# A change to a kernel

A Trainium2 kernel in Tile for eight cores. Each change is traced through the code before it is run; then its result is given, and at the end why.

## The inputs

From the reference program:

~~~python
kernel_name = 'mk_adaln_d2_jaxref_r8_6ee58f'
~~~

The reference program's inputs, by name, type and shape, before any split over the cores:

~~~text
L0_attn_x_bld: bfloat16 [32, 256, 128]
L0_attn_Wq: bfloat16 [128, 16, 64]
L0_attn_Wkv_down: bfloat16 [128, 32]
L0_attn_Wk_up: bfloat16 [32, 16, 64]
L0_attn_Wv_up: bfloat16 [32, 16, 64]
L0_attn_Wout: bfloat16 [16, 64, 128]
L0_ffn_sg_w: bfloat16 [256, 128]
L0_ffn_su_w: bfloat16 [256, 128]
L0_ffn_sd_w: bfloat16 [128, 256]
L0_ffn_router_w: bfloat16 [8, 128]
L0_ffn_routing_bias: bfloat16 [8]
L0_ffn_wg: bfloat16 [8, 256, 128]
L0_ffn_wu: bfloat16 [8, 256, 128]
L0_ffn_wd: bfloat16 [8, 128, 256]
L0_c: bfloat16 [32, 128]
L0_wmod: bfloat16 [128, 768]
L1_attn_W_z: bfloat16 [128, 128]
L1_attn_W_params: bfloat16 [96, 128]
L1_attn_conv_w: bfloat16 [128, 1, 4]
L1_attn_W_dt: bfloat16 [128, 64]
L1_attn_b_dt: bfloat16 [128]
L1_attn_A_log: bfloat16 [128, 16]
L1_attn_D: bfloat16 [128]
L1_attn_W_out: bfloat16 [128, 128]
L1_ffn_W_r: bfloat16 [128, 128]
L1_ffn_W_k: bfloat16 [128, 128]
L1_ffn_W_v: bfloat16 [128, 128]
L1_ffn_mu_r: bfloat16 [128]
L1_ffn_mu_k: bfloat16 [128]
L1_c: bfloat16 [32, 128]
L1_wmod: bfloat16 [128, 768]
~~~

## The kernel

This version passes the check below.

~~~python
import numpy as np
import concourse.bass as bass
import concourse.tile as tile
from concourse import mybir
F32, F16, BF16 = mybir.dt.float32, mybir.dt.float16, mybir.dt.bfloat16
AF = mybir.ActivationFunctionType
ALU = mybir.AluOpType
AX = mybir.AxisListType
NB = 4
T = 256
NT = NB * T
ALL = [list(range(8))]
def input_shard_spec():
    b = ("core_a", "core_b", "hbm")
    return {
        "L0_attn_x_bld": (b, None, None),
        "L0_c": (b, None),
        "L1_c": (b, None),
    }
def kernel(tc, ins, outs):
    nc = tc.nc
    ins = {k: v[:] for k, v in ins.items()}
    out = outs[0][:]
    V, S, G, PE, SP = nc.vector, nc.scalar, nc.gpsimd, nc.tensor, nc.sync
    with tc.tile_pool(name="const", bufs=1) as cp, \
         tc.tile_pool(name="work", bufs=2) as wp, \
         tc.tile_pool(name="ps1", bufs=2, space=bass.MemoryType.PSUM) as p1, \
         tc.tile_pool(name="ps2", bufs=2, space=bass.MemoryType.PSUM) as p2, \
         tc.tile_pool(name="psa", bufs=2, space=bass.MemoryType.PSUM) as pa, \
         tc.tile_pool(name="dram", bufs=1, space=bass.MemoryType.DRAM) as dp:
        def ps1(dt=F32):
            return p1.tile([128, 512 if dt == F32 else 1024], dt, name="ps1", tag="ps1")
        def ps2(dt=F32):
            return p2.tile([128, 2, 512 if dt == F32 else 1024], dt, name="ps2", tag="ps2")
        def psa(dt=F32):
            return pa.tile([128, 512], dt, name="psa", tag="psa")
        def ct(shape, dt, name):
            return cp.tile(shape, dt, name=name)
        cT = ct([128, 8], BF16, "cT")
        xb = ct([128, 8, 128], BF16, "xb")
        xsrc = ins["L0_attn_x_bld"].rearrange("b (p t) d -> p b (t d)", t=2)
        xv = xb[:].rearrange("p (b t) d -> p b (t d)", t=2)
        with nc.allow_non_contiguous_dma(reason="tiny"):
            S.dma_start(out=cT[:, 0:4], in_=ins["L0_c"].rearrange("b d -> d b"))
            S.dma_start(out=cT[:, 4:8], in_=ins["L1_c"].rearrange("b d -> d b"))
        S.dma_start(out=xv[:, 0:2], in_=xsrc[:, 0:2])
        tc.keep_in_program_order(S.preload_act_table_set("natural_log_exp_and_others"))
        wkvd = ct([128, 32], BF16, "wkvd")
        wmod = [ct([128, 768], BF16, "wmod0"), ct([128, 768], BF16, "wmod1")]
        G.dma_start(out=wmod[0][:], in_=ins["L0_wmod"])
        G.dma_start(out=wmod[1][:], in_=ins["L1_wmod"])
        wout = ct([128, 8, 128], BF16, "wout")
        G.dma_start(out=wout[:], in_=ins["L0_attn_Wout"].rearrange("(g two) k o -> (two k) g o", two=2))
        def tr(name, src, shape):
            t = ct(shape, BF16, name)
            SP.dma_start_transpose(out=t[:], in_=src)
            return t
        wkT = tr("wkT", ins["L0_attn_Wk_up"].rearrange("c h k -> c (h k)"), [128, 8, 32])
        wqT = tr("wqT", ins["L0_attn_Wq"].rearrange("d h k -> d (h k)"), [128, 8, 128])
        SP.dma_start(out=wkvd[:], in_=ins["L0_attn_Wkv_down"])
        SP.dma_start(out=xv[:, 2:4], in_=xsrc[:, 2:4])
        wvT = tr("wvT", ins["L0_attn_Wv_up"].rearrange("c h k -> c (h k)"), [128, 8, 32])
        rwT = ct([128, 8], BF16, "rwT")
        rbias = ct([128, 8], BF16, "rbias")
        cw = ct([128, 4], BF16, "cw")
        wdt = ct([128, 64], BF16, "wdt")
        vecs = ct([128, 4], BF16, "vecs")
        alog = ct([128, 16], BF16, "alog")
        sgT = tr("sgT", ins["L0_ffn_sg_w"], [128, 256])
        suT = tr("suT", ins["L0_ffn_su_w"], [128, 256])
        sdT = tr("sdT", ins["L0_ffn_sd_w"], [128, 2, 128])
        with nc.allow_non_contiguous_dma(reason="tiny"):
            SP.dma_start(out=rwT[:], in_=ins["L0_ffn_router_w"].rearrange("e d -> d e"))
            SP.dma_start(out=rbias[:], in_=ins["L0_ffn_routing_bias"].partition_broadcast(128))
        wgT = tr("wgT", ins["L0_ffn_wg"].rearrange("e i h -> (e i) h"), [128, 2048])
        wuT = tr("wuT", ins["L0_ffn_wu"].rearrange("e i h -> (e i) h"), [128, 2048])
        wdT = tr("wdT", ins["L0_ffn_wd"].rearrange("e h i -> (e h) i"), [128, 2, 1024])
        with nc.allow_non_contiguous_dma(reason="tiny"):
            SP.dma_start(out=cw[:], in_=ins["L1_attn_conv_w"].rearrange("e o k -> e (o k)"))
            SP.dma_start(out=wdt[:], in_=ins["L1_attn_W_dt"])
            SP.dma_start(out=alog[:], in_=ins["L1_attn_A_log"])
            for i, k in enumerate(("L1_attn_b_dt", "L1_attn_D", "L1_ffn_mu_r", "L1_ffn_mu_k")):
                SP.dma_start(out=vecs[:, i:i + 1], in_=ins[k].rearrange("(d o) -> d o", o=1))
        wzT = tr("wzT", ins["L1_attn_W_z"], [128, 128])
        wpT = tr("wpT", ins["L1_attn_W_params"], [128, 96])
        woT = tr("woT", ins["L1_attn_W_out"], [128, 128])
        wrT = tr("wrT", ins["L1_ffn_W_r"], [128, 128])
        wkkT = tr("wkkT", ins["L1_ffn_W_k"], [128, 128])
        wvvT = tr("wvvT", ins["L1_ffn_W_v"], [128, 128])
        idf = ct([128, 128], F32, "idf")
        V.memset(idf[:], 0.0)
        G.affine_select(out=idf[:], in_=idf[:], compare_op=ALU.not_equal, fill=1.0, base=0,
                        pattern=[[-1, 128]], channel_multiplier=1)
        idh = ct([128, 128], F16, "idh")
        V.memset(idh[:], 0.0)
        G.affine_select(out=idh[:], in_=idh[:], compare_op=ALU.not_equal, fill=1.0, base=0,
                        pattern=[[-1, 128]], channel_multiplier=1)
        ones32 = ct([128, 32], BF16, "ones32")
        V.memset(ones32[:], 1.0)
        mhalf = ct([128, 4], F32, "mhalf")
        V.memset(mhalf[:], -0.5)
        cf = ct([128, 8], F32, "cf")
        V.tensor_copy(out=cf[:], in_=cT[:])
        th = ct([128, 8], F32, "th")
        S.activation(out=th[:], in_=cf[:], func=AF.Exp, scale=-1.0)
        sc = ct([128, 8], F32, "sc")
        V.tensor_scalar_add(out=th[:], in0=th[:], scalar1=1.0)
        V.reciprocal(out=th[:], in_=th[:])
        V.tensor_tensor(out=sc[:], in0=cf[:], in1=th[:], op=ALU.mult)
        sc3 = ct([128, 2, 3, 4], BF16, "sc3")
        scv = sc[:].rearrange("p (l b) -> p l b", l=2)
        for k in range(3):
            V.tensor_copy(out=sc3[:, :, k, :], in_=scv)
            if k < 2:
                V.tensor_tensor(out=scv, in0=scv, in1=sc3[:, :, k, :], op=ALU.subtract)
        mod = ct([128, 2, 6, 4], F32, "mod")
        pm = ps1()
        for l in range(2):
            for j in range(6):
                o = (l * 6 + j) * 12
                PE.matmul(pm[:, o:o + 12], lhsT=wmod[l][:, j * 128:(j + 1) * 128],
                          rhs=sc3[:, l].rearrange("p k b -> p (k b)"), start=True, stop=True)
        V.reduce_sum(out=mod[:].rearrange("p l j b -> p (l j) b"), in_=pm[:, 0:144].rearrange("p (lj k b) -> p lj b k", k=3, b=4), axis=AX.X)
        modv = mod[:].rearrange("p l (h j) b -> p j (l h) b", j=3)
        V.tensor_scalar_add(out=modv[:, 1], in0=modv[:, 1], scalar1=1.0)
        sg = ct([128, 4, 4], F32, "sg")
        V.tensor_scalar(out=sg[:], in0=modv[:, 2], scalar1=0.0, scalar2=2.0, op0=ALU.is_ge, op1=ALU.mult)
        V.tensor_scalar_add(out=sg[:], in0=sg[:], scalar1=-1.0)
        V.tensor_tensor(out=modv[:, 2], in0=modv[:, 2], in1=sg[:], op=ALU.mult)
        V.tensor_scalar_max(out=modv[:, 2], in0=modv[:, 2], scalar1=0.25)
        V.tensor_tensor(out=modv[:, 2], in0=modv[:, 2], in1=sg[:], op=ALU.mult)
        gate = ct([128, 4, 4, 128], F32, "gate")
        gm = ct([128, 4, 4], F32, "gm")
        gscr = dp.tile([4, 4, 128], F32, name="gscr")
        V.tensor_copy(out=gm[:], in_=modv[:, 2])
        V.tensor_scalar_mul(out=gm[:, 3], in0=gm[:, 3], scalar1=0.5)
        with nc.allow_non_contiguous_dma(reason="tiny"):
            SP.dma_start(out=gscr[:].rearrange("g b d -> d (g b)"), in_=gm[:].rearrange("p g b -> p (g b)"))
        for gi in range(4):
            SP.dma_start(out=gate[:, gi], in_=gscr[gi].partition_broadcast(128))
        wqk = ct([128, 4, 128], F16, "wqk")
        pq = ps2()
        for s_ in range(16):
            g, r = s_ // 4, s_ % 4
            o, j = 64 * (g // 2), (g % 2) * 4 + r
            PE.matmul(pq[:, g // 2, (s_ % 8) * 32:(s_ % 8) * 32 + 32], lhsT=wqT[o:o + 64, j, :], rhs=wkT[o:o + 64, j, :],
                      start=True, stop=True)
        S.mul(out=wqk[:].rearrange("p (a g) m -> p a (g m)", a=2), in_=pq[:, :, 0:256], mul=0.125)
        wkv4 = ct([128, 4, 32], BF16, "wkv4")
        V.tensor_copy(out=wkv4[:], in_=wkvd[:].unsqueeze(1).broadcast_to([128, 4, 32]))
        w2 = ct([128, 4, 128], F16, "w2")
        def make_w2():
            pw = ps2()
            for s_ in range(16):
                g, r = s_ // 4, s_ % 4
                o, j = 64 * (g // 2), (g % 2) * 4 + r
                PE.matmul(pw[32 * r:32 * r + 32, g // 2, (g % 2) * 128:(g % 2) * 128 + 128], lhsT=wvT[o:o + 64, j, :], rhs=wout[o:o + 64, j, :],
                          start=True, stop=True)
            S.copy(out=w2[:].rearrange("p (a g) m -> p a (g m)", a=2), in_=pw[:, :, 0:256])
        x = ct([128, 8, 128], F32, "x")
        einv = ct([128, 4, 8], F32, "einv")
        V.memset(einv[:], float(np.exp(-1.0)))
        epst = ct([128, 1], F32, "epst")
        V.memset(epst[:], 1e-5)
        def ln(gr, src, dt=F16, act=False, ps=ps1):
            mv = wp.tile([128, 4, 2], F32, name="mv", tag="mv")
            for t in range(4):
                st = wp.tile([128, 6], F32, name="st", tag="st", bufs=4)
                V.bn_stats(out=st[:], in_=src[:, 4 * gr + t, :])
                V.bn_aggr(out=mv[:, t, :], in_=st[:])
            rs = wp.tile([128, 4], F32, name="rs", tag="rs")
            if act:
                S.activation(out=rs[:], in_=mv[:, :, 1], func=AF.Ln, bias=epst[:, 0:1])
                S.activation(out=rs[:], in_=rs[:], func=AF.Exp, scale=-0.5)
            else:
                G.tensor_scalar(out=rs[:], in0=mv[:, :, 1], scalar1=1e-5, scalar2=None, op0=ALU.add)
                G.tensor_tensor(out=rs[:], in0=rs[:], in1=mhalf[:], op=ALU.pow)
            xn = wp.tile([128, 4, 128], dt, name="xn", tag="xn" + str(dt), bufs=1 if dt == F32 else 2)
            pt = ps(dt)
            for t in range(4):
                V.tensor_scalar(out=xn[:, t, :], in0=src[:, 4 * gr + t, :], scalar1=mv[:, t, 0:1],
                                scalar2=rs[:, t:t + 1], op0=ALU.subtract, op1=ALU.mult)
                PE.transpose(out=pt[:, t * 128:(t + 1) * 128], in_=xn[:, t, :],
                             identity=(idf if dt == F32 else idh)[:])
            return pt[:, 0:512]
        def nat(ap):
            return ap.rearrange("d (p t) -> d t p", t=2)
        def tp(ap):
            return ap.rearrange("d (t p) -> d t p", t=2)
        def resid(gr, gi, ps, src):
            tmp = wp.tile([128, 2, 2, 128], F32, name="tmp", tag="tmp", bufs=1)
            xs = x[:, 4 * gr:4 * gr + 4, :].rearrange("p (b t) d -> p b t d", t=2)
            V.tensor_tensor(out=tmp[:], in0=ps.rearrange("p (b t d) -> p b t d", b=2, t=2),
                            in1=gate[:, gi, 2 * gr:2 * gr + 2].unsqueeze(2).broadcast_to([128, 2, 2, 128]), op=ALU.mult)
            V.tensor_tensor(out=x[:, 4 * gr:4 * gr + 4, :], in0=src[:, 4 * gr:4 * gr + 4, :],
                            in1=tmp[:].rearrange("p b t d -> p (b t) d"), op=ALU.add)
        h1 = ct([128, NT], F16, "h1")
        qT = ct([128, 4, NT], F16, "qT")
        latT = ct([128, NT], F16, "latT")
        lat = ct([128, 8, 32], F16, "lat")
        zT = ct([128, 4, NT], F16, "zT")
        def qk(gr):
            pt = ln(gr, xb, act=True)
            for b in (2 * gr, 2 * gr + 1):
                c0 = b * T
                if gr:
                    V.tensor_scalar(out=nat(h1[:, c0:c0 + T]), in0=tp(pt[:, (b % 2) * T:(b % 2) * T + T]), scalar1=mod[:, 0, 1, b:b + 1],
                                    scalar2=mod[:, 0, 0, b:b + 1], op0=ALU.mult, op1=ALU.add)
                else:
                    S.activation(out=nat(h1[:, c0:c0 + T]), in_=tp(pt[:, (b % 2) * T:(b % 2) * T + T]), func=AF.Identity,
                                 scale=mod[:, 0, 1, b:b + 1], bias=mod[:, 0, 0, b:b + 1])
            c0 = gr * 512
            pl = ps1()
            PE.matmul(pl[:], lhsT=wkv4[:].rearrange("p a c -> p (a c)"), rhs=h1[:, c0:c0 + 512], start=True, stop=True)
            V.tensor_copy(out=latT[:, c0:c0 + 512], in_=pl[:])
            pl = ps1()
            for t in range(4):
                PE.matmul(pl[:, 32 * t:32 * t + 32], lhsT=h1[:, c0 + 128 * t:c0 + 128 * t + 128], rhs=wkvd[:],
                          start=True, stop=True)
            V.tensor_copy(out=lat[:, 4 * gr:4 * gr + 4, :].rearrange("p a c -> p (a c)"), in_=pl[:, 0:128])
            for g in range(4):
                pq = ps1()
                PE.matmul(pq[:], lhsT=wqk[:, g, :], rhs=h1[:, c0:c0 + 512], start=True, stop=True)
                V.tensor_copy(out=qT[:, g, c0:c0 + 512], in_=pq[:])
        po_of = {}
        marks = {}
        def attn_out(b):
            c0 = b * T
            gr = b // 2
            if b % 2 == 0:
                po_of[gr] = ps1()
            po = po_of[gr]
            for t in range(2):
                o = (b % 2) * 256 + t * 128
                for g in range(4):
                    PE.matmul(po[:, o:o + 128], lhsT=zT[:, g, c0 + t * 128:c0 + t * 128 + 128], rhs=w2[:, g, :],
                              start=(g == 0), stop=(g == 3))
            if b % 2:
                resid(gr, 0, po[:], xb)
        live = {}
        def attn_s(i):
            b, g = i // 4, i % 4
            c0 = b * T
            pps = []
            for hh in range(2):
                ps = ps2()
                for k in range(2):
                    for j in range(2):
                        r = 32 * (hh * 2 + j)
                        if k == 0:
                            PE.matmul(ps[:, j, 0:256], lhsT=latT[r:r + 32, c0:c0 + 128], rhs=qT[r:r + 32, g, c0:c0 + T], start=True, stop=True)
                        else:
                            marks["s"] = PE.matmul(ps[:, j, 256:384], lhsT=latT[r:r + 32, c0 + 128:c0 + 256], rhs=qT[r:r + 32, g, c0 + 128:c0 + T], start=True, stop=True)
                pp = wp.tile([128, 2, 512], BF16, name="pp", tag="pp", bufs=4)
                marks["e"] = S.activation(out=pp[:, :, 0:384], in_=ps[:, :, 0:384], func=AF.Exp)
                dg = pp[:].rearrange("p j (k q) -> p j k q", q=256)[:, :, :, 0:128]
                marks["sel"] = G.affine_select(out=dg, in_=dg, compare_op=ALU.is_ge, fill=0.0, base=0,
                                               pattern=[[0, 2], [0, 2], [1, 128]], channel_multiplier=-1)
                pps.append(pp)
            live[i] = pps
        def attn_pv(i):
            b, g = i // 4, i % 4
            c0 = b * T
            pps = live.pop(i)
            zd = psa()
            with tc.issue_after(marks["s"].ins), tc.issue_after(marks["e"].ins):
                for k in range(2):
                    for t in range(2):
                        lh = lat[:, 2 * b + t, :] if k == 0 else ones32[:]
                        for n in range(4):
                            r = 32 * n
                            src = pps[n // 2][:, n % 2, 0:256] if t == 0 else pps[n // 2][:, n % 2, 256:384]
                            PE.matmul(zd[r:r + 32, k * 256 + t * 128:k * 256 + 256], lhsT=lh, rhs=src, start=(t == 0), stop=(t == 1))
                rd = wp.tile([128, 256], F32, name="rd", tag="rd")
                if i % 2:
                    V.reciprocal(out=rd[:], in_=zd[:, 256:512])
                else:
                    S.activation(out=rd[:], in_=zd[:, 256:512], func=AF.Ln)
                    marks["rd"] = S.activation(out=rd[:], in_=rd[:], func=AF.Exp, scale=-1.0)
            marks["z"] = V.tensor_tensor(out=tp(zT[:, g, c0:c0 + T]), in0=nat(zd[:, 0:256]), in1=nat(rd[:]), op=ALU.mult)
        h2 = ct([128, NT], F16, "h2")
        wscr = dp.tile([2, 8, 512], F16, name="wscr")
        cscr = dp.tile([2, 16, 512], F16, name="cscr")
        cB = ct([128, 2, 16, 512], F16, "cB")
        rw32 = ct([128, 8], F32, "rw32")
        rb32 = ct([128, 8], F32, "rb32")
        NE = 9
        def router(gr):
            c0 = gr * 512
            pt = ln(gr, x, F32, act=(gr == 0))
            h32 = wp.tile([128, 512], F32, name="h32", tag="h32", bufs=1)
            for b in (2 * gr, 2 * gr + 1):
                o = (b % 2) * T
                V.tensor_scalar(out=h32[:, o:o + T], in0=pt[:, o:o + T], scalar1=mod[:, 0, 4, b:b + 1], scalar2=mod[:, 0, 3, b:b + 1],
                                op0=ALU.mult, op1=ALU.add)
            S.copy(out=h2[:, c0:c0 + 512], in_=h32[:])
            pl = ps1()
            for t in range(4):
                PE.matmul(pl[:, t * 8:t * 8 + 8], lhsT=h32[:, t * 128:(t + 1) * 128], rhs=rw32[:], start=True, stop=True)
            lg = wp.tile([128, 4, 8], F32, name="lg", tag="lg")
            V.tensor_tensor(out=lg[:], in0=pl[:, 0:32].rearrange("p (t e) -> p t e", t=4),
                            in1=rb32[:].unsqueeze(1).broadcast_to([128, 4, 8]), op=ALU.add)
            pr = wp.tile([128, 4, 8], F32, name="pr", tag="pr")
            G.tensor_tensor(out=pr[:], in0=einv[:], in1=lg[:], op=ALU.pow)
            m1 = wp.tile([128, 4], F32, name="m1", tag="m1")
            V.reduce_max(out=m1[:], in_=lg[:], axis=AX.X)
            l2 = wp.tile([128, 4, 8], F32, name="l2", tag="l2")
            fl = lambda a: a[:].rearrange("p a b -> p (a b)")
            bc = m1[:].unsqueeze(2).broadcast_to([128, 4, 8])
            V.tensor_tensor(out=l2[:], in0=lg[:], in1=bc, op=ALU.is_ge)
            V.scalar_tensor_tensor(out=fl(l2), in0=fl(l2), scalar=-1e30, in1=fl(lg), op0=ALU.mult, op1=ALU.add)
            V.reduce_max(out=m1[:], in_=l2[:], axis=AX.X)
            V.tensor_tensor(out=l2[:], in0=lg[:], in1=bc, op=ALU.is_ge)
            V.tensor_scalar_add(out=pr[:], in0=pr[:], scalar1=1.0)
            V.reciprocal(out=pr[:], in_=pr[:])
            V.tensor_tensor(out=pr[:], in0=pr[:], in1=l2[:], op=ALU.mult)
            V.reduce_sum(out=m1[:], in_=pr[:], axis=AX.X)
            V.reciprocal(out=m1[:], in_=m1[:])
            wt = wp.tile([128, 8, 4], F16, name="wt", tag="wt")
            V.tensor_tensor(out=wt[:].rearrange("p e t -> p t e"), in0=pr[:], in1=bc, op=ALU.mult)
            pw_ = ps1(F16)
            PE.transpose(out=pw_[0:32, 0:128], in_=wt[:].rearrange("p e t -> p (e t)"), identity=idh[:])
            wr = wp.tile([32, 128], F16, name="wr", tag="wr")
            V.tensor_copy(out=wr[:], in_=pw_[0:32, 0:128])
            SP.dma_start(out=wscr[gr].rearrange("e (t p) -> (e t) p", t=4), in_=wr[:])
            for q in range(4):
                SP.dma_start(out=cB[:, gr, 2 * q:2 * q + 2, :], in_=wscr[gr, 2 * q:2 * q + 2, :].partition_broadcast(128))
        def experts(gr):
            acc = psa()
            c0 = gr * 512
            hx = h2[:, c0:c0 + 512]
            W, sls, hes = {}, {}, {}
            def gate_up(e):
                if e == 0:
                    W[e] = sgT[:], suT[:], sdT[:], hx
                else:
                    o = (e - 1) * 256
                    xet = wp.tile([128, 512], F16, name="xe", tag="xe", bufs=3)
                    G.tensor_tensor(out=xet[:], in0=cB[:, gr, e - 1, :], in1=hx, op=ALU.mult)
                    W[e] = wgT[:, o:o + 256], wuT[:, o:o + 256], wdT[:, :, (e - 1) * 128:e * 128], xet[:]
                pg = ps2()
                sls[e] = wp.tile([128, 2, 512], F16, name="sl", tag="sl")
                for j in range(2):
                    PE.matmul(pg[:, j, :], lhsT=W[e][0][:, j * 128:(j + 1) * 128], rhs=hx, start=True, stop=True)
                marks["silu"] = S.activation(out=sls[e][:], in_=pg[:], func=AF.Silu)
            def up(e):
                hes[e] = wp.tile([128, 2, 512], F16, name="he", tag="he", bufs=3)
                for j in range(2):
                    pu = ps1()
                    marks["pe"] = PE.matmul(pu[:], lhsT=W[e][1][:, j * 128:(j + 1) * 128], rhs=W[e][3], start=True, stop=True)
                    marks["dve"] = V.tensor_tensor(out=hes[e][:, j, :], in0=pu[:], in1=sls[e][:, j, :], op=ALU.mult)
            def down(e):
                for t in range(4):
                    for j in range(2):
                        PE.matmul(acc[:, t * 128:(t + 1) * 128], lhsT=hes[e][:, j, t * 128:(t + 1) * 128], rhs=W[e][2][:, j, :],
                                  start=(e == 0 and t == 0 and j == 0), stop=(e == NE - 1 and j == 1), skip_group_check=True)
            gate_up(0)
            for e in range(NE):
                if e + 1 < NE:
                    gate_up(e + 1)
                up(e)
                if e:
                    down(e - 1)
                yield
            down(NE - 1)
            resid(gr, 1, acc[:], x)
        h3 = ct([128, NB, T + 3], F16, "h3")
        dcw = ct([128, 4, 128], F16, "dcw")
        wdtT = ct([64, 128], BF16, "wdtT")
        vf = ct([128, 4], F32, "vf")
        A = ct([128, 16], F32, "A")
        dgA = ct([128, 16, 128], BF16, "dgA")
        dgM = ct([128, 16, 128], BF16, "dgM")
        wrA = ct([128, 2, 128], F16, "wrA")
        wkA = ct([128, 2, 128], F16, "wkA")
        h4 = ct([128, NB, T + 1], F16, "h4")
        def ssm_consts():
            V.memset(h3[:, :, 0:3], 0.0)
            V.memset(h4[:, :, 0:1], 0.0)
            idb = ct([128, 128], BF16, "idb")
            G.tensor_copy(out=idb[:], in_=idh[:])
            pt = ps1(BF16)
            PE.transpose(out=pt[0:64, 0:128], in_=wdt[:], identity=idb[:])
            V.tensor_copy(out=wdtT[:], in_=pt[0:64, 0:128])
            V.tensor_copy(out=vf[:], in_=vecs[:])
            S.activation(out=A[:], in_=alog[:], func=AF.Exp)
            V.tensor_scalar_mul(out=A[:], in0=A[:], scalar1=-1.0)
            mk = ct([128, 16], F32, "mk")
            V.tensor_scalar(out=mk[:], in0=A[:], scalar1=-1e-5, scalar2=None, op0=ALU.is_gt)
            rA = ct([128, 16], F32, "rA")
            V.tensor_scalar_add(out=rA[:], in0=A[:], scalar1=1e-10)
            V.scalar_tensor_tensor(out=rA[:], in0=mk[:], scalar=-1.0, in1=rA[:], op0=ALU.mult, op1=ALU.add)
            V.reciprocal(out=rA[:], in_=rA[:])
            nm = ct([128, 16], F32, "nm")
            V.tensor_scalar(out=nm[:], in0=mk[:], scalar1=-1.0, scalar2=1.0, op0=ALU.mult, op1=ALU.add)
            V.tensor_tensor(out=rA[:], in0=rA[:], in1=nm[:], op=ALU.mult)
            omu = ct([128, 2], F32, "omu")
            V.tensor_scalar(out=omu[:], in0=vf[:, 2:4], scalar1=-1.0, scalar2=1.0, op0=ALU.mult, op1=ALU.add)
            bi = lambda n: idb[:].unsqueeze(1).broadcast_to([128, n, 128])
            bs = lambda v, n: v.unsqueeze(2).broadcast_to([128, n, 128])
            G.tensor_tensor(out=dcw[:], in0=bi(4), in1=bs(cw[:], 4), op=ALU.mult)
            G.tensor_tensor(out=dgA[:], in0=bi(16), in1=bs(rA[:], 16), op=ALU.mult)
            G.tensor_tensor(out=dgM[:], in0=bi(16), in1=bs(mk[:], 16), op=ALU.mult)
            for i, (wa, w) in enumerate(((wrA, wrT), (wkA, wkkT))):
                G.tensor_scalar(out=wa[:, 0, :], in0=w[:], scalar1=vf[:, 2 + i:3 + i], scalar2=0.0, op0=ALU.mult, op1=ALU.add)
                G.tensor_scalar(out=wa[:, 1, :], in0=w[:], scalar1=omu[:, i:i + 1], scalar2=0.0, op0=ALU.mult, op1=ALU.add)
        sz = ct([128, NT], F16, "sz")
        u = ct([128, NT], F16, "u")
        uS = ct([128, NB, T], F16, "uS")
        dtS = ct([128, NB, T], F32, "dtS")
        dtu = ct([128, NB, T], BF16, "dtu")
        ut = ct([64, NT], F16, "ut")
        cTs = ct([16, NT], F16, "cTs")
        def fl2(ap):
            return ap.rearrange("p b t -> p (b t)")
        def ssm_pre(gr, ps):
            c0 = gr * 512
            B = slice(2 * gr, 2 * gr + 2)
            pt = ln(gr, x, ps=ps)
            for b in (2 * gr, 2 * gr + 1):
                o = (b % 2) * T
                S.activation(out=nat(h3[:, b, 3:]), in_=tp(pt[:, o:o + T]), func=AF.Identity, scale=mod[:, 1, 1, b:b + 1], bias=mod[:, 1, 0, b:b + 1])
            yield
            pc = ps()
            for k in range(4):
                PE.matmul(pc[:], lhsT=dcw[:, k, :], rhs=h3[:, B, k:k + T], start=(k == 0), stop=(k == 3))
            S.activation(out=u[:, c0:c0 + 512], in_=pc[:], func=AF.Silu)
            pp_ = ps()
            PE.matmul(pp_[0:64, :], lhsT=wpT[:, 0:64], rhs=h3[:, B, 3:], start=True, stop=True)
            V.tensor_copy(out=ut[:, c0:c0 + 512], in_=pp_[0:64, :])
            yield
            pz = ps()
            PE.matmul(pz[:], lhsT=wzT[:], rhs=h3[:, B, 3:], start=True, stop=True)
            S.activation(out=sz[:, c0:c0 + 512], in_=pz[:], func=AF.Silu)
            pd = ps()
            PE.matmul(pd[:], lhsT=wdtT[:], rhs=ut[:, c0:c0 + 512], start=True, stop=True)
            pdr = pd[:].rearrange("p (b t) -> p b t", b=2)
            S.activation(out=dtS[:, B, 1:], in_=pdr[:, :, 0:T - 1], func=AF.Softplus, bias=vf[:, 0:1])
            S.activation(out=dtS[:, B, 0:1], in_=pdr[:, :, 0:1], func=AF.Softplus, bias=vf[:, 0:1])
            u2 = u[:, c0:c0 + 512].rearrange("p (b t) -> p b t", b=2)
            V.tensor_copy(out=uS[:, B, 1:], in_=u2[:, :, 0:T - 1])
            V.tensor_copy(out=uS[:, B, 0:1], in_=u2[:, :, 0:1])
            G.tensor_tensor(out=dtu[:, B], in0=dtS[:, B], in1=uS[:, B], op=ALU.mult)
            yield
            pcT = ps()
            PE.matmul(pcT[0:16, :], lhsT=wpT[:, 80:96], rhs=h3[:, B, 3:], start=True, stop=True)
            V.tensor_copy(out=cTs[:, c0:c0 + 512], in_=pcT[0:16, :])
            SP.dma_start(out=cscr[gr], in_=cTs[:, c0:c0 + 512])
            for q in range(4):
                SP.dma_start(out=cB[:, gr, q * 4:q * 4 + 4, :], in_=cscr[gr, q * 4:q * 4 + 4, :].partition_broadcast(128))
            yield
        yg = ct([128, NT], F16, "yg")
        def ssm(gr):
            c0 = gr * 512
            B = slice(2 * gr, 2 * gr + 2)
            y = psa()
            live2 = {}
            pfs = {}
            def front(n):
                a = wp.tile([128, 2, T], F32, name="a", tag="a", bufs=4)
                S.activation(out=a[:], in_=dtS[:, B], func=AF.Exp, scale=A[:, n:n + 1])
                ee = wp.tile([128, 2, T], F16, name="ee", tag="ee", bufs=3)
                marks["act"] = S.activation(out=ee[:], in_=a[:], func=AF.Copy, bias=-1.0)
                fa = wp.tile([128, 2, T], F16, name="fa", tag="fa", bufs=3)
                marks["pool"] = G.tensor_tensor(out=fa[:], in0=ee[:], in1=uS[:, B], op=ALU.mult)
                if n % 2 == 0:
                    pfs[n // 2] = ps2()
                pf = pfs[n // 2][:, n % 2, :]
                PE.matmul(pf, lhsT=dgA[:, n, :], rhs=fl2(fa[:]), start=True, stop=False)
                marks["pe"] = PE.matmul(pf, lhsT=dgM[:, n, :], rhs=fl2(dtu[:, B]), start=False, stop=True)
                live2[n] = a, pf
            def back(n):
                a, pf = live2.pop(n)
                hs = wp.tile([128, 2, T], F16, name="hs", tag="hs", bufs=3)
                for b in range(2):
                    V.tensor_tensor_scan(out=hs[:, b, :], data0=a[:, b, :], data1=pf[:, b * T:b * T + T],
                                         initial=0.0, op0=ALU.mult, op1=ALU.add)
                hc = wp.tile([128, 2, T], F16, name="hc", tag="hc", bufs=3)
                marks["dve"] = V.tensor_tensor(out=fl2(hc[:]), in0=fl2(hs[:]), in1=cB[:, gr, n, :], op=ALU.mult)
                PE.matmul(y[:], lhsT=idh[:], rhs=fl2(hc[:]), start=(n == 0), stop=(n == 15))
            front(0)
            front(1)
            for n in range(16):
                if n + 2 < 16:
                    front(n + 2)
                back(n)
                yield
            ysb = wp.tile([128, 512], F32, name="ysb", tag="ysb", bufs=1)
            V.scalar_tensor_tensor(out=ysb[:], in0=u[:, c0:c0 + 512], scalar=vf[:, 1:2], in1=y[:], op0=ALU.mult, op1=ALU.add)
            for b in range(2):
                V.tensor_tensor(out=tp(yg[:, c0 + b * T:c0 + b * T + T]), in0=nat(ysb[:, b * T:b * T + T]),
                                in1=nat(sz[:, c0 + b * T:c0 + b * T + T]), op=ALU.mult)
        mine = ct([128, 2, 2, 256], BF16, "mine")
        every = ct([128, 2, 8, 2, 256], BF16, "every")
        def tail(gr):
            c0 = gr * 512
            B = slice(2 * gr, 2 * gr + 2)
            po = ps1()
            for t in range(4):
                PE.matmul(po[:, t * 128:(t + 1) * 128], lhsT=yg[:, c0 + t * 128:c0 + t * 128 + 128], rhs=woT[:], start=True, stop=True)
            resid(gr, 2, po[:], x)
            yield
            pt = ln(gr, x)
            for b in (2 * gr, 2 * gr + 1):
                o = (b % 2) * T
                S.activation(out=nat(h4[:, b, 1:]), in_=tp(pt[:, o:o + T]), func=AF.Identity, scale=mod[:, 1, 4, b:b + 1], bias=mod[:, 1, 3, b:b + 1])
            yield
            pk, pr_ = ps1(), ps1()
            for i in range(2):
                PE.matmul(pk[:], lhsT=wkA[:, i, :], rhs=h4[:, B, 1 - i:T + 1 - i], start=(i == 0), stop=(i == 1))
            for b in range(2):
                for t in range(2):
                    for i in range(2):
                        PE.matmul(pr_[:, b * T + t * 128:b * T + t * 128 + 128], lhsT=h4[:, 2 * gr + b, 1 - i + t:T + 1 - i:2], rhs=wrA[:, i, :],
                                  start=(i == 0), stop=(i == 1))
            ka = wp.tile([128, 512], F16, name="ka", tag="ka", bufs=1)
            S.activation(out=ka[:], in_=pk[:], func=AF.Relu)
            k2 = wp.tile([128, 512], F16, name="k2", tag="k2", bufs=1)
            for b in range(2):
                o = b * T
                V.tensor_tensor(out=tp(k2[:, o:o + T]), in0=nat(ka[:, o:o + T]), in1=nat(ka[:, o:o + T]), op=ALU.mult)
            tr_ = wp.tile([128, 512], F32, name="tr_", tag="tr_", bufs=1)
            S.activation(out=tr_[:], in_=pr_[:], func=AF.Tanh, scale=0.5)
            rg = wp.tile([128, 2, 2, 128], F32, name="rg", tag="rg", bufs=1)
            v4 = lambda ap: ap.rearrange("p (b t d) -> p b t d", b=2, t=2)
            for b in range(2):
                V.scalar_tensor_tensor(out=rg[:, b], in0=v4(tr_[:])[:, b], scalar=1.0,
                                       in1=gate[:, 3, 2 * gr + b].unsqueeze(1).broadcast_to([128, 2, 128]), op0=ALU.add, op1=ALU.mult)
            yield
            pv = ps1()
            for t in range(4):
                PE.matmul(pv[:, t * 128:(t + 1) * 128], lhsT=k2[:, t * 128:(t + 1) * 128], rhs=wvvT[:], start=True, stop=True)
            V.tensor_tensor(out=rg[:], in0=rg[:], in1=v4(pv[:]), op=ALU.mult)
            V.tensor_tensor(out=mine[:, gr].rearrange("p b (t d) -> p (b t) d", t=2), in0=rg[:].rearrange("p b t d -> p (b t) d"),
                            in1=x[:, 4 * gr:4 * gr + 4, :], op=ALU.add)
            send(gr)
            yield
        def send(gr):
            with tc.collective(replica_groups=ALL, shared_outs=[every[:, gr]], sems=1) as cc:
                (recv,) = cc.sems
                inc = cc.remote_dma_broadcast_einops(every[:, gr], mine[:, gr], remote_sem=recv, repeat="R p b d -> S p R b d")
                cc.wait_inc(recv, inc, acquire=[every[:, gr]])
            for b in range(2):
                SP.dma_start(out=out.rearrange("(r b) (p t) d -> b p r (t d)", b=NB, t=2)[2 * gr + b], in_=every[:, gr, :, b, :])
        def weave(main, filler=None, at=()):
            for i, _ in enumerate(main):
                if filler is not None and i in at:
                    next(filler, None)
            if filler is not None:
                for _ in filler:
                    pass
        qk(0)
        make_w2()
        attn_s(0)
        for i in range(16):
            if i == 1:
                with tc.issue_after(marks["s"].ins), tc.issue_after(marks["e"].ins):
                    qk(1)
            if i < 15:
                attn_s(i + 1)
            attn_pv(i)
            if i % 4 == 1 and i > 4:
                with tc.issue_after(marks["s"].ins):
                    attn_out(i // 4 - 1)
            if i == 5:
                V.tensor_copy(out=rw32[:], in_=rwT[:])
                V.tensor_copy(out=rb32[:], in_=rbias[:])
            if i == 10:
                router(0)
        attn_out(3)
        router(1)
        with tc.issue_after(marks["sel"].ins), tc.issue_after(marks["rd"].ins), tc.issue_after(marks["z"].ins):
            for gr in range(2):
                G.memset(every[:, gr, 0, 0, 0:1], 0.0)
            ssm_consts()
        with tc.issue_after(marks["e"].ins), tc.issue_after(marks["rd"].ins):
            weave(experts(0))
        weave(experts(1), ssm_pre(0, psa), at=(1, 3, 4, 5))
        weave(ssm(0), ssm_pre(1, ps1), at=(1, 3, 4, 5))
        weave(ssm(1), tail(0), at=(2, 5, 8, 11))
        for _ in tail(1):
            pass
~~~

## The check

Each version is built for the chip and then run in the instruction-level simulator with its race detector on. The run must end, and the outputs must be finite and agree with the reference within bounds. A version can fail by a data race, a semaphore race, a deadlock, NaN or inf, wrong values, a read of memory that it has not written, or a refusal by the build. The simulator fills memory that was never written with NaN and refuses most reads of bytes that still belong to an earlier tile. Tile gives a tile its slot at its first write; tiles of one tag take their slots in the order in which the code first writes them, while other ready work may be reordered; a deadlock over slots is found when the kernel is built.

## Change 1, to the kernel above

~~~diff
--- before.py
+++ after.py
@@ -158,8 +158,6 @@
                           start=True, stop=True)
             S.copy(out=w2[:].rearrange("p (a g) m -> p a (g m)", a=2), in_=pw[:, :, 0:256])
         x = ct([128, 8, 128], F32, "x")
-        einv = ct([128, 4, 8], F32, "einv")
-        V.memset(einv[:], float(np.exp(-1.0)))
         epst = ct([128, 1], F32, "epst")
         V.memset(epst[:], 1e-5)
         def ln(gr, src, dt=F16, act=False, ps=ps1):
@@ -176,13 +174,16 @@
                 G.tensor_scalar(out=rs[:], in0=mv[:, :, 1], scalar1=1e-5, scalar2=None, op0=ALU.add)
                 G.tensor_tensor(out=rs[:], in0=rs[:], in1=mhalf[:], op=ALU.pow)
             xn = wp.tile([128, 4, 128], dt, name="xn", tag="xn" + str(dt), bufs=1 if dt == F32 else 2)
-            pt = ps(dt)
             for t in range(4):
                 V.tensor_scalar(out=xn[:, t, :], in0=src[:, 4 * gr + t, :], scalar1=mv[:, t, 0:1],
                                 scalar2=rs[:, t:t + 1], op0=ALU.subtract, op1=ALU.mult)
-                PE.transpose(out=pt[:, t * 128:(t + 1) * 128], in_=xn[:, t, :],
-                             identity=(idf if dt == F32 else idh)[:])
-            return pt[:, 0:512]
+            def trans():
+                pt = ps(dt)
+                for t in range(4):
+                    PE.transpose(out=pt[:, t * 128:(t + 1) * 128], in_=xn[:, t, :],
+                                 identity=(idf if dt == F32 else idh)[:])
+                return pt[:, 0:512]
+            return trans
         def nat(ap):
             return ap.rearrange("d (p t) -> d t p", t=2)
         def tp(ap):
@@ -195,12 +196,17 @@
             V.tensor_tensor(out=x[:, 4 * gr:4 * gr + 4, :], in0=src[:, 4 * gr:4 * gr + 4, :],
                             in1=tmp[:].rearrange("p b t d -> p (b t) d"), op=ALU.add)
         h1 = ct([128, NT], F16, "h1")
-        qT = ct([128, 4, NT], F16, "qT")
+        qz = ct([128, 2, 8, 2, 256], BF16, "qz")
+        qzv = qz[:].rearrange("p g r b d -> p (g r b d)").bitcast(F16).rearrange("p (k g c) -> p k g c", k=2, g=4)
+        qT, zT = qzv[:, 0], qzv[:, 1]
         latT = ct([128, NT], F16, "latT")
         lat = ct([128, 8, 32], F16, "lat")
-        zT = ct([128, 4, NT], F16, "zT")
         def qk(gr):
-            pt = ln(gr, xb, act=True)
+            tr_ = ln(gr, xb, act=True)
+            yield
+            yield
+            pt = tr_()
+            yield
             for b in (2 * gr, 2 * gr + 1):
                 c0 = b * T
                 if gr:
@@ -209,16 +215,19 @@
                 else:
                     S.activation(out=nat(h1[:, c0:c0 + T]), in_=tp(pt[:, (b % 2) * T:(b % 2) * T + T]), func=AF.Identity,
                                  scale=mod[:, 0, 1, b:b + 1], bias=mod[:, 0, 0, b:b + 1])
+            yield
             c0 = gr * 512
             pl = ps1()
             PE.matmul(pl[:], lhsT=wkv4[:].rearrange("p a c -> p (a c)"), rhs=h1[:, c0:c0 + 512], start=True, stop=True)
             V.tensor_copy(out=latT[:, c0:c0 + 512], in_=pl[:])
+            yield
             pl = ps1()
             for t in range(4):
                 PE.matmul(pl[:, 32 * t:32 * t + 32], lhsT=h1[:, c0 + 128 * t:c0 + 128 * t + 128], rhs=wkvd[:],
                           start=True, stop=True)
             V.tensor_copy(out=lat[:, 4 * gr:4 * gr + 4, :].rearrange("p a c -> p (a c)"), in_=pl[:, 0:128])
             for g in range(4):
+                yield
                 pq = ps1()
                 PE.matmul(pq[:], lhsT=wqk[:, g, :], rhs=h1[:, c0:c0 + 512], start=True, stop=True)
                 V.tensor_copy(out=qT[:, g, c0:c0 + 512], in_=pq[:])
@@ -231,6 +240,7 @@
                 po_of[gr] = ps1()
             po = po_of[gr]
             for t in range(2):
+                yield
                 o = (b % 2) * 256 + t * 128
                 for g in range(4):
                     PE.matmul(po[:, o:o + 128], lhsT=zT[:, g, c0 + t * 128:c0 + t * 128 + 128], rhs=w2[:, g, :],
@@ -238,46 +248,49 @@
             if b % 2:
                 resid(gr, 0, po[:], xb)
         live = {}
-        def attn_s(i):
+        def attn_s(h):
+            i, hh = h // 2, h % 2
             b, g = i // 4, i % 4
             c0 = b * T
-            pps = []
-            for hh in range(2):
-                ps = ps2()
-                for k in range(2):
-                    for j in range(2):
-                        r = 32 * (hh * 2 + j)
-                        if k == 0:
-                            PE.matmul(ps[:, j, 0:256], lhsT=latT[r:r + 32, c0:c0 + 128], rhs=qT[r:r + 32, g, c0:c0 + T], start=True, stop=True)
-                        else:
-                            marks["s"] = PE.matmul(ps[:, j, 256:384], lhsT=latT[r:r + 32, c0 + 128:c0 + 256], rhs=qT[r:r + 32, g, c0 + 128:c0 + T], start=True, stop=True)
-                pp = wp.tile([128, 2, 512], BF16, name="pp", tag="pp", bufs=4)
-                marks["e"] = S.activation(out=pp[:, :, 0:384], in_=ps[:, :, 0:384], func=AF.Exp)
-                dg = pp[:].rearrange("p j (k q) -> p j k q", q=256)[:, :, :, 0:128]
-                marks["sel"] = G.affine_select(out=dg, in_=dg, compare_op=ALU.is_ge, fill=0.0, base=0,
-                                               pattern=[[0, 2], [0, 2], [1, 128]], channel_multiplier=-1)
-                pps.append(pp)
-            live[i] = pps
-        def attn_pv(i):
+            ps = ps2()
+            for k in range(2):
+                for j in range(2):
+                    r = 32 * (hh * 2 + j)
+                    if k == 0:
+                        PE.matmul(ps[:, j, 0:256], lhsT=latT[r:r + 32, c0:c0 + 128], rhs=qT[r:r + 32, g, c0:c0 + T], start=True, stop=True)
+                    else:
+                        PE.matmul(ps[:, j, 256:384], lhsT=latT[r:r + 32, c0 + 128:c0 + 256], rhs=qT[r:r + 32, g, c0 + 128:c0 + T], start=True, stop=True)
+            return ps
+        def attn_e(h, ps):
+            pp = wp.tile([128, 2, 512], BF16, name="pp", tag="pp", bufs=6)
+            S.activation(out=pp[:, :, 0:384], in_=ps[:, :, 0:384], func=AF.Exp)
+            dg = pp[:].rearrange("p j (k q) -> p j k q", q=256)[:, :, :, 0:128]
+            marks["sel"] = G.affine_select(out=dg, in_=dg, compare_op=ALU.is_ge, fill=0.0, base=0,
+                                           pattern=[[0, 2], [0, 2], [1, 128]], channel_multiplier=-1)
+            live.setdefault(h // 2, []).append(pp)
+        def attn_pv(i, k):
             b, g = i // 4, i % 4
             c0 = b * T
-            pps = live.pop(i)
-            zd = psa()
-            with tc.issue_after(marks["s"].ins), tc.issue_after(marks["e"].ins):
-                for k in range(2):
-                    for t in range(2):
-                        lh = lat[:, 2 * b + t, :] if k == 0 else ones32[:]
-                        for n in range(4):
-                            r = 32 * n
-                            src = pps[n // 2][:, n % 2, 0:256] if t == 0 else pps[n // 2][:, n % 2, 256:384]
-                            PE.matmul(zd[r:r + 32, k * 256 + t * 128:k * 256 + 256], lhsT=lh, rhs=src, start=(t == 0), stop=(t == 1))
+            if k == 0:
+                live[i].append(psa())
+            zd = live[i][2]
+            for t in range(2):
+                lh = lat[:, 2 * b + t, :] if k else ones32[:]
+                for n in range(4):
+                    r = 32 * n
+                    src = live[i][n // 2][:, n % 2, 0:256] if t == 0 else live[i][n // 2][:, n % 2, 256:384]
+                    PE.matmul(zd[r:r + 32, k * 256 + t * 128:k * 256 + 256], lhsT=lh, rhs=src, start=(t == 0), stop=(t == 1))
+            if k == 0:
                 rd = wp.tile([128, 256], F32, name="rd", tag="rd")
+                live[i].append(rd)
                 if i % 2:
-                    V.reciprocal(out=rd[:], in_=zd[:, 256:512])
+                    V.reciprocal(out=rd[:], in_=zd[:, 0:256])
                 else:
-                    S.activation(out=rd[:], in_=zd[:, 256:512], func=AF.Ln)
-                    marks["rd"] = S.activation(out=rd[:], in_=rd[:], func=AF.Exp, scale=-1.0)
-            marks["z"] = V.tensor_tensor(out=tp(zT[:, g, c0:c0 + T]), in0=nat(zd[:, 0:256]), in1=nat(rd[:]), op=ALU.mult)
+                    S.activation(out=rd[:], in_=zd[:, 0:256], func=AF.Ln)
+                    S.activation(out=rd[:], in_=rd[:], func=AF.Exp, scale=-1.0)
+            else:
+                rd = live.pop(i)[3]
+                marks["z"] = V.tensor_tensor(out=tp(zT[:, g, c0:c0 + T]), in0=nat(zd[:, 256:512]), in1=nat(rd[:]), op=ALU.mult)
         h2 = ct([128, NT], F16, "h2")
         wscr = dp.tile([2, 8, 512], F16, name="wscr")
         cscr = dp.tile([2, 16, 512], F16, name="cscr")
@@ -287,21 +300,27 @@
         NE = 9
         def router(gr):
             c0 = gr * 512
-            pt = ln(gr, x, F32, act=(gr == 0))
+            tr_ = ln(gr, x, F32, act=(gr == 0))
+            yield
+            yield
+            pt = tr_()
+            yield
             h32 = wp.tile([128, 512], F32, name="h32", tag="h32", bufs=1)
             for b in (2 * gr, 2 * gr + 1):
                 o = (b % 2) * T
                 V.tensor_scalar(out=h32[:, o:o + T], in0=pt[:, o:o + T], scalar1=mod[:, 0, 4, b:b + 1], scalar2=mod[:, 0, 3, b:b + 1],
                                 op0=ALU.mult, op1=ALU.add)
-            S.copy(out=h2[:, c0:c0 + 512], in_=h32[:])
+            G.tensor_copy(out=h2[:, c0:c0 + 512], in_=h32[:])
+            yield
             pl = ps1()
             for t in range(4):
                 PE.matmul(pl[:, t * 8:t * 8 + 8], lhsT=h32[:, t * 128:(t + 1) * 128], rhs=rw32[:], start=True, stop=True)
+            yield
             lg = wp.tile([128, 4, 8], F32, name="lg", tag="lg")
             V.tensor_tensor(out=lg[:], in0=pl[:, 0:32].rearrange("p (t e) -> p t e", t=4),
                             in1=rb32[:].unsqueeze(1).broadcast_to([128, 4, 8]), op=ALU.add)
             pr = wp.tile([128, 4, 8], F32, name="pr", tag="pr")
-            G.tensor_tensor(out=pr[:], in0=einv[:], in1=lg[:], op=ALU.pow)
+            S.activation(out=pr[:], in_=lg[:], func=AF.Exp, scale=-1.0)
             m1 = wp.tile([128, 4], F32, name="m1", tag="m1")
             V.reduce_max(out=m1[:], in_=lg[:], axis=AX.X)
             l2 = wp.tile([128, 4, 8], F32, name="l2", tag="l2")
@@ -318,6 +337,9 @@
             V.reciprocal(out=m1[:], in_=m1[:])
             wt = wp.tile([128, 8, 4], F16, name="wt", tag="wt")
             V.tensor_tensor(out=wt[:].rearrange("p e t -> p t e"), in0=pr[:], in1=bc, op=ALU.mult)
+            yield
+            yield
+            yield
             pw_ = ps1(F16)
             PE.transpose(out=pw_[0:32, 0:128], in_=wt[:].rearrange("p e t -> p (e t)"), identity=idh[:])
             wr = wp.tile([32, 128], F16, name="wr", tag="wr")
@@ -377,12 +399,15 @@
         def ssm_consts():
             V.memset(h3[:, :, 0:3], 0.0)
             V.memset(h4[:, :, 0:1], 0.0)
+            V.tensor_copy(out=rw32[:], in_=rwT[:])
+            V.tensor_copy(out=rb32[:], in_=rbias[:])
+            V.tensor_copy(out=vf[:], in_=vecs[:])
             idb = ct([128, 128], BF16, "idb")
-            G.tensor_copy(out=idb[:], in_=idh[:])
+            V.tensor_copy(out=idb[:], in_=idh[:])
+            yield
             pt = ps1(BF16)
             PE.transpose(out=pt[0:64, 0:128], in_=wdt[:], identity=idb[:])
             V.tensor_copy(out=wdtT[:], in_=pt[0:64, 0:128])
-            V.tensor_copy(out=vf[:], in_=vecs[:])
             S.activation(out=A[:], in_=alog[:], func=AF.Exp)
             V.tensor_scalar_mul(out=A[:], in0=A[:], scalar1=-1.0)
             mk = ct([128, 16], F32, "mk")
@@ -396,14 +421,21 @@
             V.tensor_tensor(out=rA[:], in0=rA[:], in1=nm[:], op=ALU.mult)
             omu = ct([128, 2], F32, "omu")
             V.tensor_scalar(out=omu[:], in0=vf[:, 2:4], scalar1=-1.0, scalar2=1.0, op0=ALU.mult, op1=ALU.add)
+            yield
             bi = lambda n: idb[:].unsqueeze(1).broadcast_to([128, n, 128])
             bs = lambda v, n: v.unsqueeze(2).broadcast_to([128, n, 128])
             G.tensor_tensor(out=dcw[:], in0=bi(4), in1=bs(cw[:], 4), op=ALU.mult)
-            G.tensor_tensor(out=dgA[:], in0=bi(16), in1=bs(rA[:], 16), op=ALU.mult)
-            G.tensor_tensor(out=dgM[:], in0=bi(16), in1=bs(mk[:], 16), op=ALU.mult)
+            yield
+            for q in range(4):
+                o = slice(4 * q, 4 * q + 4)
+                G.tensor_tensor(out=dgA[:, o], in0=bi(4), in1=bs(rA[:, o], 4), op=ALU.mult)
+                yield
+                G.tensor_tensor(out=dgM[:, o], in0=bi(4), in1=bs(mk[:, o], 4), op=ALU.mult)
+                yield
             for i, (wa, w) in enumerate(((wrA, wrT), (wkA, wkkT))):
                 G.tensor_scalar(out=wa[:, 0, :], in0=w[:], scalar1=vf[:, 2 + i:3 + i], scalar2=0.0, op0=ALU.mult, op1=ALU.add)
                 G.tensor_scalar(out=wa[:, 1, :], in0=w[:], scalar1=omu[:, i:i + 1], scalar2=0.0, op0=ALU.mult, op1=ALU.add)
+                yield
         sz = ct([128, NT], F16, "sz")
         u = ct([128, NT], F16, "u")
         uS = ct([128, NB, T], F16, "uS")
@@ -416,7 +448,11 @@
         def ssm_pre(gr, ps):
             c0 = gr * 512
             B = slice(2 * gr, 2 * gr + 2)
-            pt = ln(gr, x, ps=ps)
+            tr_ = ln(gr, x, ps=ps)
+            yield
+            yield
+            pt = tr_()
+            yield
             for b in (2 * gr, 2 * gr + 1):
                 o = (b % 2) * T
                 S.activation(out=nat(h3[:, b, 3:]), in_=tp(pt[:, o:o + T]), func=AF.Identity, scale=mod[:, 1, 1, b:b + 1], bias=mod[:, 1, 0, b:b + 1])
@@ -491,7 +527,7 @@
                 V.tensor_tensor(out=tp(yg[:, c0 + b * T:c0 + b * T + T]), in0=nat(ysb[:, b * T:b * T + T]),
                                 in1=nat(sz[:, c0 + b * T:c0 + b * T + T]), op=ALU.mult)
         mine = ct([128, 2, 2, 256], BF16, "mine")
-        every = ct([128, 2, 8, 2, 256], BF16, "every")
+        every = qz
         def tail(gr):
             c0 = gr * 512
             B = slice(2 * gr, 2 * gr + 2)
@@ -500,7 +536,11 @@
                 PE.matmul(po[:, t * 128:(t + 1) * 128], lhsT=yg[:, c0 + t * 128:c0 + t * 128 + 128], rhs=woT[:], start=True, stop=True)
             resid(gr, 2, po[:], x)
             yield
-            pt = ln(gr, x)
+            tr_ = ln(gr, x)
+            yield
+            yield
+            pt = tr_()
+            yield
             for b in (2 * gr, 2 * gr + 1):
                 o = (b % 2) * T
                 S.activation(out=nat(h4[:, b, 1:]), in_=tp(pt[:, o:o + T]), func=AF.Identity, scale=mod[:, 1, 4, b:b + 1], bias=mod[:, 1, 3, b:b + 1])
@@ -549,34 +589,50 @@
             if filler is not None:
                 for _ in filler:
                     pass
-        qk(0)
+        def drain(g):
+            for _ in g:
+                pass
+        ET = mybir.EngineType
+        drain(qk(0))
         make_w2()
-        attn_s(0)
-        for i in range(16):
-            if i == 1:
-                with tc.issue_after(marks["s"].ins), tc.issue_after(marks["e"].ins):
-                    qk(1)
-            if i < 15:
-                attn_s(i + 1)
-            attn_pv(i)
-            if i % 4 == 1 and i > 4:
-                with tc.issue_after(marks["s"].ins):
-                    attn_out(i // 4 - 1)
-            if i == 5:
-                V.tensor_copy(out=rw32[:], in_=rwT[:])
-                V.tensor_copy(out=rb32[:], in_=rbias[:])
-            if i == 10:
-                router(0)
-        attn_out(3)
-        router(1)
-        with tc.issue_after(marks["sel"].ins), tc.issue_after(marks["rd"].ins), tc.issue_after(marks["z"].ins):
+        fill = {h: [] for h in range(36)}
+        def place(gen, hs):
+            for h in hs:
+                fill[h].append(gen)
+        place(qk(1), range(1, 13))
+        place(attn_out(0), range(10, 13))
+        place(ssm_consts(), [12, 13, 14, 15, 16, 17, 18, 19, 20, 21, 22, 23, 24, 25])
+        place(attn_out(1), range(18, 21))
+        place(router(0), range(22, 34))
+        place(attn_out(2), range(26, 29))
+        with tc.manual_schedule(engines={ET.PE, ET.Activation}):
+            pss = {0: attn_s(0), 1: attn_s(1)}
+            for h in range(34):
+                if h < 32:
+                    attn_e(h, pss.pop(h))
+                if h + 2 < 32:
+                    pss[h + 2] = attn_s(h + 2)
+                if h >= 2:
+                    attn_pv(h // 2 - 1, h % 2)
+                for gen in fill[h]:
+                    next(gen, None)
+            drain(attn_out(3))
+        for gs in fill.values():
+            for gen in gs:
+                drain(gen)
+        with tc.issue_after(marks["sel"].ins):
             for gr in range(2):
                 G.memset(every[:, gr, 0, 0, 0:1], 0.0)
-            ssm_consts()
-        with tc.issue_after(marks["e"].ins), tc.issue_after(marks["rd"].ins):
-            weave(experts(0))
-        weave(experts(1), ssm_pre(0, psa), at=(1, 3, 4, 5))
-        weave(ssm(0), ssm_pre(1, ps1), at=(1, 3, 4, 5))
-        weave(ssm(1), tail(0), at=(2, 5, 8, 11))
+        ex0 = experts(0)
+        rt1 = router(1)
+        for i in range(12):
+            next(rt1, None)
+            if i in (3, 5, 7, 9, 11):
+                next(ex0, None)
+        drain(rt1)
+        weave(ex0)
+        weave(experts(1), ssm_pre(0, psa), at=(0, 1, 2, 3, 4, 5, 6))
+        weave(ssm(0), ssm_pre(1, ps1), at=(0, 1, 2, 3, 4, 5, 6))
+        weave(ssm(1), tail(0), at=(2, 3, 4, 5, 6, 8, 10))
         for _ in tail(1):
             pass
~~~

### Trace

1. Hunks in order.
- `einv` goes.
- `ln` returns a closure `trans` that takes the PSUM tile and transposes later.
- `qT` and `zT` become F16 views of one tile `qz`, and later `every = qz`.
- `qk`, `attn_out`, `router` and `ssm_consts` become generators; `ssm_pre` and `tail` gain yields.
- `attn_s` is split into `attn_s`/`attn_e` per half-step `h`; `pp` has bufs 6. `attn_pv(i, k)` does the sums first, in `zd[:, 0:256]`.
- Router: `h2` is copied on G, and `pr` comes from an Exp on S.
- `ssm_consts` takes over `rw32`, `rb32`, `vf`; `dgA`/`dgM` are built in quarters.
- The driver uses `fill`, `place` and `manual_schedule` on PE and Activation; the router/experts order and the `at` lists are new.

2. `ln`. `trans` closes over `xn`, `dt`, `ps`. `xn` is written before the return and read at `pt = tr_()`. F16 `xn` has two slots, F32 one. Between an `ln` and its `trans` no further `ln` of the same dtype is traced except across separate generators: `qk(1)` is F16 alone, `router` F32 alone. `tail` later rebinds `tr_` to a tile, but after `pt = tr_()`. Closed.

3. The view. `qz` holds 2·8·2·256 = 8192 two-byte elements, 16 KiB per partition. `(k g c)` with k=2, g=4 gives c=1024 = NT. So `qT` is bytes 0–8191, and `zT` 8192–16383, which are `every[:, 0]` and `every[:, 1]`. Space shrinks: 16 KiB saved, `pp` grows 2·2048 bytes.

4. `qk(1)`, placed at h=1..12. Its trips: ln; empty; transpose; affine; `latT`; `lat`; then g=0..3 on trips 7 to 10, so it ends at h=10. The first reader of batch 2 is `attn_s(16)`, traced at h=14. Written first.

5. `attn_pv`. At h=2: i=0, k=0; `live[0]` holds pp0 and pp1, then `zd` at index 2, `rd` at 3. At h=3: k=1, `zd = live[i][2]` is read before `live.pop(i)[3]`. Last: h=32 and 33 give i=15. `attn_e` stops at 31 and `attn_s` at h+2=31. Indices hold.
Does `start=True` for k=1 harm the sums? The Trainium skill's PSUM page says that it clears bits and not data; k=0's group is already finished in each quadrant, and its 128-column t=1 pass accumulated before. The sums stay. PE writing k=1 while V or S reads the sums in the same bank would collide, but both go through the tile `zd`, and same-bank accesses of two engines within a tensor are serialised.

6. Slots under the fixed PE and ACT order, as a possible deadlock.
- `ps2`: two written ahead (0, 1). At each h, `attn_e(h)` reads tile h before `attn_s(h+2)` asks for a slot.
- `pp`: at h=5 live are 2, 3, 4, 5; six slots.
- `psa`: `zd` lives from h=2i+2 to 2i+3; two slots.
- `ps1`, two slots: `attn_out(0)` first writes `po` at h=11 and it is read at h=20. Between them only `ssm_consts`' `pt` at h=13 is written and read. `router(0)`: `pt` written h=24, read h=25; `pl` written h=26, read h=27 before `attn_out(2)`'s `po` is first written at h=27; `pw_` at h=30 takes the other slot. `po` lives to `attn_out(3)`, which is drained after the loop.
Every release is traced before the request that needs it, so no cycle appears.

7. Data for those generators. `attn_out(0)` needs i=0..3, done at h=9, matmuls at 11 and 12. `attn_out(1)` needs i≤7, done h=17, placed 18–20. `attn_out(2)` needs i≤11, done h=25, placed 26–28. `attn_out(3)` follows h=33. `router(0)` reads `x` from h=22, written by `resid` at h=20; `rw32` is written at h=12, read at h=26. `ssm_consts` has 14 trips for 14 placed steps. The quarters 0:4 to 12:16 cover all 16.

8. Operands. `G.tensor_copy` reads `h32` and writes `h2`, both SBUF; `idb` moves to V, also SBUF. No GpSimd PSUM access is added. exp(-lg) equals the former (1/e)^lg up to table error; the ScalarE page of the Trainium skill gives at most about 187 ULP for Exp over [-10, 10], small, and the top-two choice uses `lg`, not `pr`.

9. Router(1) with `ex0`. `router(1)` writes `pt` on trip i=2 and reads it at i=3 before `next(ex0)`; `pl` is written at i=4, read at i=5 before `next(ex0)`; `pw_` is written and read inside i=8. `ex0` reads `cB[:, 0]` loaded by `router(0)`. `ex0` yields nine times; five are taken, `weave` takes the rest.

10. Weaves. `ssm_pre` has 7 yields against 7 entries. With `psa`, `acc` holds one slot from `down(0)`; `pt`, `pc`, `pp_`, `pz`, `pd`, `pcT` use the other in turn, each read before the next is written. Its `cB[:, 0]` writes come after `experts(0)` ended. `tail` has 7 yields for 7 entries; `pk` and `pr_` take both `ps1` slots with `pt` already read.

11. The alias with remote writes: can a fast peer broadcast into `every[:, 0]` while a slow core still reads `qT`? The send names `shared_outs=[every[:, gr]]`, and the peers wait for this core's ready signal. That region is part of the same tile `qz`, so earlier PE reads of `qT` and `zT` lie in its access history ahead of the collective. The memset of one element in each half is traced after `drain(attn_out(3))`, so it also follows the readers of that element. `issue_after(marks["sel"].ins)` only orders G further. The final DMAs read `every` after `wait_inc` with `acquire`. The half-tile is wholly overwritten by eight ranks. Closed by the tile's own history.

12. Removed names: `marks["s"]`, `["e"]`, `["rd"]` have no remaining use; `marks["sel"]` is set in `attn_e`.

13. No fault was met. The riskiest new access is the remote broadcast into `qz`, closed by `shared_outs=[every[:, gr]]` on the tile that the attention reads. A deadlock in the fixed order is next, and the slot count in step 6 speaks against it. The forecast is a pass.

Verdict before the run: it passes the check (chance of passing: 77 in 100).

### Result

The version passed the check.

## Why change 1 passed

A near version was refused by the build:

~~~text
ValueError: Not enough space for pool "work" with 64.6875 kb per partition, max_allocated=0 in MemoryType.SB. There was 61.5 kb per partition left
Pool allocated at kernel.py:33
~~~

From that version to this one:

~~~diff
--- before.py
+++ after.py
@@ -197,8 +197,9 @@
                             in1=tmp[:].rearrange("p b t d -> p (b t) d"), op=ALU.add)
         h1 = ct([128, NT], F16, "h1")
-        qT = ct([128, 4, NT], F16, "qT")
+        qz = ct([128, 2, 8, 2, 256], BF16, "qz")
+        qzv = qz[:].rearrange("p g r b d -> p (g r b d)").bitcast(F16).rearrange("p (k g c) -> p k g c", k=2, g=4)
+        qT, zT = qzv[:, 0], qzv[:, 1]
         latT = ct([128, NT], F16, "latT")
         lat = ct([128, 8, 32], F16, "lat")
-        zT = ct([128, 4, NT], F16, "zT")
         def qk(gr):
             tr_ = ln(gr, xb, act=True)
@@ -527,5 +528,5 @@
                                 in1=nat(sz[:, c0 + b * T:c0 + b * T + T]), op=ALU.mult)
         mine = ct([128, 2, 2, 256], BF16, "mine")
-        every = ct([128, 2, 8, 2, 256], BF16, "every")
+        every = qz
         def tail(gr):
             c0 = gr * 512
~~~

The place that could most easily have broken is SBUF space. `pp` goes from `bufs=4` to `bufs=6`; each `pp` is 2·512 BF16, 2 KiB per partition, so pool "work" grows by 4 KiB. In the near version `qT`, `zT` and `every` were three tiles: 8 + 8 + 16 KiB. Its build stopped because "work" needed 64.6875 KiB and 61.5 KiB were left, 3.1875 KiB short.

Here `qz = ct([128, 2, 8, 2, 256], BF16, "qz")` holds 16 KiB. `qT, zT = qzv[:, 0], qzv[:, 1]` are its two 8 KiB halves and `every = qz` reuses it, so 16 KiB go. On the message's own figures 77.5 KiB would be left for 64.6875.

The saving brings a new risk: peers push into bytes that held `qT` and `zT`. The code closes it. Both names are views of the one tile that `shared_outs=[every[:, gr]]` declares, so the earlier reads stand in its access history before the collective. `acquire=[every[:, gr]]` makes the output DMAs, the later reads of those bytes, wait for the announced count. No run shows a version without that declaration.

On a chip. No chip run of this version is shown, and a pass in the simulator leaves that open.

The trace in hindsight. The forecast was right. Step 11 decides the alias; step 3 has the space facts: 16 KiB saved against 2·2048 bytes added.

Step 13 leaves space out of its ranking when it says "A deadlock in the fixed order is next": the only near failure shown is space, 3.1875 KiB short without the shared tile. Step 1 is false in one detail: `ssm_consts` does not take over `vf`, whose copy it already held; the copy only moves up within it.

Step 11's "the peers wait for this core's ready signal" rests on builder behaviour that the kernel does not print, though Tile's description mentions such signals. Step 6's slot order was checked for the attention loop: `pt` at h=24, `pl` at h=26, `po` at h=27, `pw_` at h=30 agree with the placements.

The pass settles the deadlock and space doubts for the build, and the alias for the simulator only.

To carry over. When a change deepens a pool and makes one tile serve as attention operands and later as a broadcast destination, add up the bytes first, then check that every old reader goes through the tile named in `shared_outs`.
